# A change to a kernel

A Trainium2 kernel in raw Bass. Each change is traced through the code before it is run; then its result is given, and at the end why.

## The inputs

The reference program's inputs, by name, type and shape:

~~~text
x: float32 [8, 128, 512]
itok_B_2_6: int32 [8]
itok_Bx16_0_63: int32 [8, 16]
itok_B_207_1644: int32 [8]
condB_codebook: float32 [8]
itok_B_3_7: int32 [8]
L0_cond_W_gate: float32 [1376, 512]
L0_cond_W_up: float32 [1376, 512]
L0_cond_W_down: float32 [512, 1376]
L0_cond_A_gate: float32 [1, 16, 16, 512]
L0_cond_B_gate: float32 [1, 16, 1376, 16]
L0_cond_A_up: float32 [1, 16, 16, 512]
L0_cond_B_up: float32 [1, 16, 1376, 16]
L0_cond_A_down: float32 [1, 16, 16, 1376]
L0_cond_B_down: float32 [1, 16, 512, 16]
L1_cond_Wq: float32 [4096, 512]
L1_cond_Wk: float32 [1024, 512]
L1_cond_Wv: float32 [1024, 512]
L1_cond_Wo: float32 [512, 4096]
L1_cond_q_norm_w: float32 [128]
L1_cond_k_norm_w: float32 [128]
L1_cond_k_cache: float32 [64, 32, 8, 128]
L1_cond_v_cache: float32 [64, 32, 8, 128]
L2_cond_weight: float32 [512, 512]
L2_cond_scale_log: float32 [512, 4, 1]
L2_cond_lora_A: float32 [64, 512]
L2_cond_lora_B: float32 [512, 64]
L3_cond_weight: float32 [8, 512, 512]
~~~

## The kernel

This version passes the check below. Parts that the changes do not touch are left out, as marked.

~~~python
from contextlib import ExitStack
import numpy as np
import concourse.bass as bass
from concourse import mybir
F32 = mybir.dt.float32
F32R = mybir.dt.float32r
BF16 = mybir.dt.bfloat16
I32 = mybir.dt.int32
ALU = mybir.AluOpType
ACT = mybir.ActivationFunctionType
AX_X = mybir.AxisListType.X
P = 128
B, T, HID = 8, 128, 512
# ... lines 14 to 21 left out
D, HQ, HK = 128, 32, 8
REP = HQ // HK
NPP, PSIZE = 16, 32
L = NPP * PSIZE
LC = L // P
KEYS = L + T
KC = KEYS // P
SPLIT = KEYS // 2
QW = REP * D
QKV = QW + 2 * D
UNITS = HK * B
# ... lines 33 to 45 left out
class Unit:
    def __init__(self, turn, k):
        self.turn, self.k = turn, k
    def __add__(self, n):
        return Unit(self.turn, self.k + n)
    def exists(self):
        return self.turn is not None or 0 <= self.k < UNITS
    @property
    def seq(self):
        return self.k % B
    @property
    def head(self):
        return self.k // B if self.turn is None else self.turn + self.k // B
    def count(self, per, n):
        return self.k * per + n if self.turn is None else self.turn * (B * per) + (self.k * per + n)
    def heads(self, per, n):
        return (self.k // B) * per + n if self.turn is None else self.turn * per + ((self.k // B) * per + n)
def run_steps(engine, step):
    for k in (-1, 0, 1):
        step(Unit(None, k))
    with engine.Fori(0, HK - 1) as turn:
        for k in range(2, 2 + B):
            step(Unit(turn, k))
    for k in range(UNITS - B + 2, UNITS + 2):
        step(Unit(None, k))
# ... lines 71 to 76 stand in the diff
    ctx = ExitStack()
    with ctx:
        def dram(name, shape):
            return nc.dram_tensor(name, shape, F32, kind="Internal").ap()
        def sem(name):
            return ctx.enter_context(nc.semaphore(name))
        def keep(name, shape, dt=F32):
            return ctx.enter_context(nc.sbuf_tensor(name, shape, dt))
        k_pages = dram("k_pages", (B, L, HK, D))
        v_pages = dram("v_pages", (B, L, HK, D))
# ... lines 87 to 89 left out
        ring0 = ctx.enter_context(nc.psum_tensor("ring0", [P, 512], F32))
        ring1 = ctx.enter_context(nc.psum_tensor("ring1", [P, 512], F32))
        o_ps = ctx.enter_context(nc.psum_tensor("o_ps", [P, 512], F32))
        proj_ps = ctx.enter_context(nc.psum_tensor("proj_ps", [P, 512], F32))
        score_ps = [sc0, sc1]
        ring = [ring0, ring1]
# ... lines 96 to 101 left out
        ident = keep("ident", [P, P])
        half_neg = keep("half_neg", [P, 8])
        idx = keep("idx", [1, B * NPP + 2 * B], I32)
        l0 = ExitStack()
        def l0_sb(name, shape, dt=F32):
            return l0.enter_context(nc.sbuf_tensor(name, shape, dt))
# ... lines 108 to 129 left out
        nw = l0_sb("nw", [P, 3, D])
        l0.close()
        l1 = ExitStack()
        def l1_sb(name, shape, dt=F32):
            return l1.enter_context(nc.sbuf_tensor(name, shape, dt))
        xh = l1_sb("xh", [P, B, C, T], F32R)
        xl = l1_sb("xl", [P, B, C, T], F32R)
# ... lines 137 to 144 stand in the diff
        k_sb = l1_sb("k_sb", [P, D])
        sq_q = l1_sb("sq_q", [P, QW])
        sq_k = l1_sb("sq_k", [P, D])
        q_cos = l1_sb("q_cos", [P, QW])
        q_sin = l1_sb("q_sin", [P, QW])
        k_cos = l1_sb("k_cos", [P, D])
        k_sin = l1_sb("k_sin", [P, D])
        qTh = l1_sb("qTh", [P, 2, QW], F32R)
# ... lines 153 to 161 stand in the diff
        rstd = l1_sb("rstd", [P, 2, 8])
        top = l1_sb("top", [P, 8])
        bias = l1_sb("bias", [P, 8])
        total = l1_sb("total", [P, 8])
        inv = l1_sb("inv", [P, 8])
        l1.close()
        l2 = ExitStack()
        def l2_sb(name, shape, dt=F32):
            return l2.enter_context(nc.sbuf_tensor(name, shape, dt))
# ... lines 171 to 173 left out
        x3T = l2_sb("x3T", [P, 2, C, T])
        l2.close()
        names = """idx_in x_in xT_in xT_in2 lbg_in2 lbu_in2 lag_in lau_in lad_in lbg_in lbu_in lbd_in wd_in l2_in code_in nw_in len_in
# ... lines 177 to 192 stand in the diff
        @block.sync
        def _(sp):
            def load(dst, src, s):
                sp.dma_start(dst, src).then_inc(s, 16)
# ... lines 197 to 200 left out
            sp.wait_ge(S["idx_in"], 48)
            def adapter(b):
                return sp.value_load(idx[0:1, B * NPP + b:B * NPP + b + 1], min_val=0, max_val=15)
# ... lines 204 to 225 left out
            for b in range(B):
                for j in range(NPP):
                    n = b * NPP + j
                    pg = sp.value_load(idx[0:1, n:n + 1], min_val=0, max_val=63)
                    for src, dst in (("k_cache", k_pages), ("v_cache", v_pages)):
                        load(dst[b, j * PSIZE:(j + 1) * PSIZE, :, :].rearrange("s h d -> s (h d)"),
                             ins[src][bass.ds(pg, 1), :, :, :].rearrange("a s h d -> (a s) (h d)"), page_in[b])
# ... lines 233 to 247 stand in the diff
                             ).then_inc(stage_in[c % 2], 16)
            def load_wo(u, h):
                sp.dma_start(stage[:, h % 2, 0:HID],
                             ins["WoT"][bass.ds(u.head, 1), :, h, :].rearrange("a p n -> (a p) n")
                             ).then_inc(stage_in[h % 2], 16)
            def step(u):
                if u.k == -1:
                    first = u + 1
                    sp.wait_ge(S["down"], B)
# ... lines 257 to 273 stand in the diff
                        load_wqkv(u + 3, c)
                if u.seq == 6 and (u + 2).exists():
                    for c in range(2, C):
                        sp.wait_ge(S["wqkv_l"], (u + 2).heads(C, c - 1))
                        load_wqkv(u + 2, c)
                    for h in range(2):
                        sp.wait_ge(S["wqkv_l"], (u + 2).heads(C, h + 3))
                        load_wo(u + 2, h)
                if u.seq == 1 and u.k > 1 and u.exists():
                    for h in range(2, REP):
                        sp.wait_ge(S["wo_l"], u.heads(REP, h - 1))
                        load_wo(u, h)
            run_steps(sp, step)
            sp.wait_ge(S["kv_done"], UNITS)
            load(w2[:, :, :], w2_dram, S["w2_loaded"])
            for b in range(B):
                if b >= 2:
                    sp.wait_ge(S["l3_done"], b - 1)
                a = sp.value_load(idx[0:1, B * NPP + B + b:B * NPP + B + b + 1], min_val=0, max_val=7)
                load(w3[:, b % 2, :, :], ins["W3T"][bass.ds(a, 1), :, :, :].rearrange("a p c n -> (a p) c n"), w3_load[b % 2])
            for b in range(B):
                sp.wait_ge(S["x4_added"], b + 1)
                load(out[b, :, :], x_sb[:, b, :], S["stored"])
            sp.wait_ge(S["stored"], 16 * B)
        @block.gpsimd
        def _(pool):
            pool.memset(ident[:, :], 0.0).then_inc(S["ident_set"], 1)
# ... lines 301 to 311 left out
            pool.memset(half_neg[:, :], -0.5).then_inc(S["const_set"], 1)
            pool.iota(pos_i[:, :], pattern=[[0, B]], base=0, channel_multiplier=1).then_inc(S["iota_set"], 1)
            pool.iota(key_i[:, :], pattern=[[1, L]], base=0, channel_multiplier=0).then_inc(S["iota_set"], 1)
# ... lines 315 to 318 left out
            pool.dma_start(nw[:, 2, 0:D // 2], ins["inv_freq"].partition_broadcast(P)).then_inc(S["nw_in"], 16)
# ... lines 320 to 333 left out
            for j in range(HALF):
                r = slice(j * RANK, (j + 1) * RANK)
                n = B * NPP + HALF + j
# ... lines 337 to 351 stand in the diff
                    pool.tensor_tensor(
# ... lines 353 to 364 stand in the diff
                for s in range(2):
                    pool.tensor_tensor(k_sin[:, s * 64:(s + 1) * 64], k_sb[:, (1 - s) * 64:(2 - s) * 64],
                                       rope_tab[:, 3, b, s * 64:(s + 1) * 64], ALU.mult).then_inc(S["ksin"], 1)
                pool.wait_ge(S["k_var"], n.count(1, 1))
                if n.turn is not None or n.k >= 2:
# ... lines 370 to 375 stand in the diff
        def _(act_e):
            act_e.wait_ge(S["ang_ready"], 2)
            for n in range(2):
                act_e.activation(prep[:, 4 + n, :], prep[:, 2 + n, :], ACT.Sin).then_inc(S["sin_ready"], 1)
            def group_scale(g):
# ... lines 381 to 383 left out
                act_e.activation(prep[:, 2, :], ring[1][:, :], ACT.Copy).then_inc(S["delta_copied"], 1)
                act_e.wait_ge(S["w2_in"], 32 * (g + 1))
                act_e.activation(prep[:, 1, :], prep[:, 1, :], ACT.Exp).then_inc(S["scale_exp"], 1)
            for hf in range(2):
                for m in range(FC):
# ... lines 389 to 392 left out
                    act_e.activation(e_sb[0:rows(m), n % 2, :], gate_ps[n % 2][0:rows(m), :], ACT.Exp,
                                     scale=-1.0).then_inc(S["exp_g"], 1)
                    if hf == 0 and m % 2 == 0 and m < 2 * C:
                        group_scale(m // 2)
            for b in range(B):
                act_e.wait_ge(S["x1T"], b + 1)
                act_e.activation(xh[:, b, :, :], ring[b % 2][:, :].rearrange("p (c t) -> p c t", c=C),
                                 ACT.Copy).then_inc(S["x1h"], 1)
            def split_wqkv(u, c):
                if c < 2 and (u.turn is not None or u.k >= B):
                    act_e.wait_ge(S["kv_done"], (u).count(1, 0))
                act_e.wait_ge(stage_in[c % 2], staged(u, "in", c))
                act_e.activation(wh[:, c, :], stage[:, c % 2, :], ACT.Copy).then_inc(S["wqkv_h"], 1)
            def split_wo(u, h):
                if h < 1 and (u.turn is not None or u.k >= B):
                    act_e.wait_ge(S["y"], u.count(1, -1))
                act_e.wait_ge(stage_in[h % 2], staged(u, "out", h))
# ... lines 410 to 449 stand in the diff
                    if after:
# ... lines 451 to 468 stand in the diff
                        act_e.wait_ge(S["kcos"], u.count(1, 1))
                        act_e.wait_ge(S["ksin"], u.count(2, 2))
# ... lines 471 to 491 stand in the diff
                    act_e.wait_ge(S["knT"], n.count(1, 1))
                    act_e.activation(kTh[:, n.k % 2, L:KEYS], ring[1][:, 0:T], ACT.Copy).then_inc(S["knh"], 1)
                if u.seq == 6 and (u + 2).exists():
                    for c in (0, 1):
                        split_wqkv(u + 2, c)
            run_steps(act_e, step)
            for b in range(B):
# ... lines 499 to 501 left out
                act_e.activation(x2T[:, b % 2, :, :], ring[0][:, :].rearrange("p (c t) -> p c t", c=C),
                                 ACT.Copy).then_inc(S["x2T_copied"], 1)
# ... lines 504 to 506 left out
                act_e.activation(x3T[:, b % 2, :, :], ring[1][:, :].rearrange("p (c t) -> p c t", c=C),
                                 ACT.Copy).then_inc(S["x3T_copied"], 1)
        @block.tensor
        def _(pe):
            mm = nc.tensor.matmul
            pe.wait_ge(S["ident_set"], 2)
            pe.wait_ge(S["l2_in"], 32)
            def delta(g):
                if g:
                    pe.wait_ge(S["delta_copied"], g)
                mm(ring[1][:, :], l2a[:, g * P:(g + 1) * P], l2b[:, :], start=True, stop=True).then_inc(S["delta"], 1)
            for hf in range(2):
# ... lines 519 to 557 left out
                for j in range(HALF):
# ... lines 559 to 566 left out
                    mm(down_ps[b % 2], tb[:, 2, ts], lbd[:, hf, :], start=False, stop=True).then_inc(S["down"], 1)
# ... lines 568 to 589 left out
            def scores(u, h):
                hs = slice(h * D, (h + 1) * D)
                par = u.k % 2
                if h == 0:
                    for name in ("qh", "ql", "kch", "kcl", "knh", "knl"):
                        pe.wait_ge(S[name], u.count(1, 1))
                if h >= 2:
                    pe.wait_ge(S["topped"], u.count(REP, h - 1))
                elif u.turn is not None or u.k >= 1:
                    pe.wait_ge(S["topped"], u.count(REP, h - 1))
                for s in range(2):
                    ks = slice(s * SPLIT, (s + 1) * SPLIT)
                    for k, (a, w) in enumerate(((qTh, kTh), (qTh, kTl), (qTl, kTh))):
                        i = mm(score_ps[h % 2][:, s, 0:SPLIT], a[:, par, hs], w[:, par, ks], start=k == 0, stop=k == 2)
# ... lines 604 to 628 stand in the diff
                pe.wait_ge(S["oh"], pp.count(1, 1))
# ... lines 630 to 636 stand in the diff
                    pe.wait_ge(S["wo_h"], pp.heads(REP, REP))
                    pe.wait_ge(S["wo_l"], pp.heads(REP, REP))
                k = 0
                for h in range(REP):
                    hs = slice(h * D, (h + 1) * D)
                    for a, w in ((oTh, woh), (oTh, wol), (oTl, woh)):
                        i = mm(proj_ps[:, :], a[:, hs], w[:, h, :], start=k == 0, stop=k == 3 * REP - 1)
# ... lines 644 to 668 stand in the diff
            def step(u):
                n, p, pp = u + 1, u + -1, u + -2
                if u.exists():
                    scores(u, 0)
                if p.exists():
                    transpose_p(p, 0)
# ... lines 675 to 680 stand in the diff
                    if pp.exists():
# ... lines 682 to 712 stand in the diff
                if b >= 1:
                    pe.wait_ge(S["x4_added"], b)
                for c in range(C):
                    i = mm(down_ps[1], x3T[:, b % 2, c, :], w3[:, b % 2, c, :], start=c == 0, stop=c == C - 1)
                i.then_inc(S["l3_done"], 1)
            def turn_x(b, slot, name, waits):
                for w, v in waits:
                    pe.wait_ge(S[w], v)
# ... lines 721 to 727 stand in the diff
                pe.wait_ge(S["x2T_copied"], b + 1)
                if b >= 1:
                    pe.wait_ge(S["x3_added"], b)
                for c in range(C):
                    i = mm(down_ps[0], x2T[:, b % 2, c, :], w2[:, c, :], start=c == 0, stop=c == C - 1)
# ... lines 733 to 742 left out
        def _(dve):
# ... lines 744 to 783 left out
            for n in range(2):
                v.tensor_tensor(rope_tab[:, 2 * n, :, 0:64], cos, wide(n, 0), ALU.mult)
                v.tensor_tensor(rope_tab[:, 2 * n, :, 64:128], cos, wide(n, 1), ALU.mult).then_inc(S["rope_ready"], 1)
                v.tensor_tensor(rope_tab[:, 2 * n + 1, :, 64:128], sin, wide(n, 0), ALU.mult)
                v.scalar_tensor_tensor(rope_tab[:, 2 * n + 1, :, 0:64], sin, -1.0, wide(n, 1),
                                       ALU.mult, ALU.mult).then_inc(S["rope_ready"], 1)
# ... lines 790 to 797 left out
            def weight2(g):
                w, scale, delta, tmp, norm = (prep[:, n, :] for n in range(5))
# ... lines 800 to 817 left out
                v.tensor_tensor(w, tmp, delta, ALU.add).then_inc(S["w2_ready"], 1)
            dve.wait_ge(S["blk_set"], 3)
            for hf in range(2):
                dve.wait_ge(S["t_gate"], hf + 1)
                v.tensor_tensor(tb[:, 0, :], ring[0][0:LR, :], blk[:, :], ALU.mult).then_inc(S["tb_gate"], 1)
                dve.wait_ge(S["t_up"], hf + 1)
                v.tensor_tensor(tb[:, 1, :], ring[1][0:LR, :], blk[:, :], ALU.mult).then_inc(S["tb_up"], 1)
                for m in range(FC):
# ... lines 826 to 829 left out
                    v.tensor_scalar(e, e, 1.0, None, ALU.add).then_inc(S["inv_g"], 1)
                    dve.wait_ge(S["inv_g"], 2 * n + 1)
                    v.reciprocal(r_sb[0:r, :], e).then_inc(S["inv_g"], 1)
                    dve.wait_ge(S["inv_g"], 2 * n + 2)
                    v.tensor_tensor(e, gate_ps[n % 2][0:r, :], r_sb[0:r, :], ALU.mult).then_inc(S["gated"], 1)
# ... lines 835 to 838 left out
                    v.tensor_tensor(act[0:r, m, :], e, up_ps[n % 2][0:r, :], ALU.mult).then_inc(S["act_set"], 1)
# ... lines 840 to 842 left out
                v.tensor_tensor(tb[:, 2, :], ring[0][0:LR, :], blk[:, :], ALU.mult).then_inc(S["tb_down"], 1)
                if hf == 0:
                    dve.wait_ge(S["x_in"], 16)
                for j in range(HALF):
                    b = hf * HALF + j
                    dve.wait_ge(S["down"], b + 1)
                    v.tensor_tensor(x_sb[:, b, :], x_sb[:, b, :], down_ps[b % 2], ALU.add).then_inc(S["x1_added"], 1)
            for b in range(B):
                dve.wait_ge(S["x1h"], b + 1)
                v.tensor_tensor(xl[:, b, :, :], ring[b % 2][:, :].rearrange("p (c t) -> p c t", c=C),
                                xh[:, b, :, :].bitcast(F32), ALU.subtract).then_inc(S["x1l"], 1)
            def split_wqkv(u, c):
                dve.wait_ge(S["wqkv_h"], u.heads(C, c + 1))
                v.tensor_tensor(wl[:, c, :], stage[:, c % 2, :], wh[:, c, :].bitcast(F32), ALU.subtract
                                ).then_inc(S["wqkv_l"], 1)
            def split_wo(u, h):
                dve.wait_ge(S["wo_h"], u.heads(REP, h + 1))
                v.tensor_tensor(wol[:, h, :], stage[:, h % 2, 0:HID], woh[:, h, :].bitcast(F32), ALU.subtract
# ... lines 861 to 870 stand in the diff
                                       accum_out=top[:, h:h + 1]).then_inc(S["topped"], 1)
                dve.wait_ge(S["topped"], u.count(REP, h + 1))
                if h == 0:
                    dve.wait_ge(S["q_pow"], u.count(1, 1))
                if u.turn is not None or u.k >= 1:
# ... lines 876 to 889 stand in the diff
                    for c in range(C):
                        split_wqkv(n, c)
                    for h in range(REP):
                        split_wo(n, h)
                elif u.seq == 7 and n.exists():
                    for c in (2, 3):
                        split_wqkv(n, c)
                if pp.exists():
                    dve.wait_ge(S["oh"], pp.count(1, 1))
# ... lines 899 to 911 stand in the diff
                        dve.wait_ge(S["qT"], n.count(1, 0))
                    v.tensor_tensor(q_cos[:, :].rearrange("p (h d) -> p h d", h=REP),
# ... lines 914 to 919 stand in the diff
                    v.tensor_reduce(var[:, par, 0:REP], sq_q[:, :].rearrange("p (h d) -> p h d", h=REP), AX_X, ALU.add
                                    ).then_inc(S["q_ss"], 1)
# ... lines 922 to 938 stand in the diff
                    v.tensor_tensor(k_cos[:, :], k_sb[:, :], rope_tab[:, 2, n.seq, :], ALU.mult).then_inc(S["kcos"], 1)
                    dve.wait_ge(S["k_sq"], n.count(1, 1))
                    if n.turn is not None or n.k >= 2:
                        dve.wait_ge(S["k_pow"], n.count(1, -1))
                    v.tensor_reduce(var[:, par, REP:REP + 1], sq_k[:, :], AX_X, ALU.add).then_inc(S["k_ss"], 1)
# ... lines 944 to 972 stand in the diff
            run_steps(dve, step)
            def add3(b):
                dve.wait_ge(S["l2_done"], b + 1)
                v.tensor_tensor(x_sb[:, b, :], x_sb[:, b, :], down_ps[0], ALU.add).then_inc(S["x3_added"], 1)
            def add4(b):
                dve.wait_ge(S["l3_done"], b + 1)
                dve.wait_ge(S["x3_added"], b + 1)
                v.tensor_tensor(x_sb[:, b, :], x_sb[:, b, :], down_ps[1], ALU.add).then_inc(S["x4_added"], 1)
            dve.wait_ge(S["y_added"], UNITS)
# ... lines 982 to 986 left out
def kernel(**inputs):
# ... lines 988 to 999 left out
    wq = g["L1_cond_Wq"].T.reshape(HID, HK, QW)
    wk = g["L1_cond_Wk"].T.reshape(HID, HK, D)
    wv = g["L1_cond_Wv"].T.reshape(HID, HK, D)
    arrays = {
        "x": g["x"],
        "xT": blocks(g["x"].reshape(B * T, HID).T),
        "pages": g["itok_Bx16_0_63"],
        "ad0": g["itok_B_2_6"],
# ... lines 1008 to 1014 stand in the diff
        "AgT": lora_in(g["L0_cond_A_gate"]),
        "AuT": lora_in(g["L0_cond_A_up"]),
# ... lines 1017 to 1021 left out
        "Wqkv": blocks(_np.concatenate([wq, wk, wv], axis=2).transpose(1, 0, 2)),
        "WoT": g["L1_cond_Wo"].T.reshape(HK, REP, D, HID).transpose(0, 2, 1, 3),
# ... lines 1024 to 1041 left out
~~~

## The check

Each version is built for the chip and then run in the instruction-level simulator with its race detector on. The run must end, and the outputs must be finite and agree with the reference within bounds. A version can fail by a data race, a semaphore race, a deadlock, NaN or inf, wrong values, a read of memory that it has not written, or a refusal by the build. The simulator fills memory that was never written with NaN and refuses most reads of bytes that still belong to an earlier tile.

## Change 1, to the kernel above

~~~diff
--- before.py
+++ after.py
@@ -71,6 +71,8 @@
 def staged(u, kind, c):
     n = c // 2 + 1 + (2 if kind == "out" else 0)
     return u.heads(4 * 16, 16 * n)
+def p_slot(u, h):
+    return 2 * (u.k % 2) + h if h < 2 else 2 + h
 def rows(m):
     return P if m < FC - 1 else FTAIL
 def cond_resid_kernel(nc, ins, out):
@@ -137,8 +139,12 @@
         wh = l1_sb("wh", [P, C, QKV], F32R)
         wl = l1_sb("wl", [P, C, QKV], F32R)
         stage = l1_sb("stage", [P, 2, QKV])
-        k_raw = l1_sb("k_raw", [P, 2, LC, D])
-        v_sb = l1_sb("v_sb", [P, 4, KC, D])
+        k_raw = l1_sb("k_raw", [P, LC, D])
+        v_raw = l1_sb("v_raw", [P, LC, D])
+        vh = l1_sb("vh", [P, 2, LC, D], F32R)
+        vl = l1_sb("vl", [P, 2, LC, D], F32R)
+        vnh = l1_sb("vnh", [P, 4, D], F32R)
+        vnl = l1_sb("vnl", [P, 4, D], F32R)
         woh = l1_sb("woh", [P, REP, HID], F32R)
         wol = l1_sb("wol", [P, REP, HID], F32R)
         q_sb = l1_sb("q_sb", [P, QW])
@@ -153,9 +159,9 @@
         qTl = l1_sb("qTl", [P, 2, QW], F32R)
         kTh = l1_sb("kTh", [P, 2, KEYS], F32R)
         kTl = l1_sb("kTl", [P, 2, KEYS], F32R)
-        s_sb = l1_sb("s_sb", [P, 2, KEYS])
-        p_sb = l1_sb("p_sb", [P, 2, REP, KEYS])
-        pT = l1_sb("pT", [P, KC, QW])
+        p_sb = l1_sb("p_sb", [P, 6, KEYS])
+        pTh = l1_sb("pTh", [P, KC, QW], F32R)
+        pTl = l1_sb("pTl", [P, KC, QW], F32R)
         oTh = l1_sb("oTh", [P, QW], F32R)
         oTl = l1_sb("oTl", [P, QW], F32R)
         var = l1_sb("var", [P, 2, 8])
@@ -177,16 +183,17 @@
         ident_set iota_set blk_set const_set w2_put w2_in w2_ready delta delta_copied scale_exp w2_loaded
         t_gate t_up tb_gate tb_up gate_up exp_g inv_g gated act_set t_down tb_down down x1_added
         step_done ang_ready sin_ready rope_ready mask_ready x1T x1h x1l wqkv_h wqkv_l wo_h wo_l
-        q_done kv_done q_copied k_copied v_copied q_sq k_sq q_ss k_ss q_var k_var q_pow k_pow
+        q_done kv_done q_copied k_copied q_sq k_sq q_ss k_ss q_var k_var q_pow k_pow
         qcos qsin qrope kcos ksin ksum krope kcT qT knT kch qh knh kcl ql knl
-        score max_begun topped biased exped inverted normed pt pt_copied pv oh ol y y_added
+        score max_begun topped biased exped inverted normed_v normed_s pt pth ptl pv
+        vh_set vl_set vnh_set vnl_set oh ol y y_added
         x2T_done x2T_copied l2_done x3_added x3T_done x3T_copied l3_done x4_added stored""".split()
         S = {n: sem(n) for n in names}
         w_in = [sem(f"w_in_{n}") for n in range(8)]
         page_in = [sem(f"page_in_{b}") for b in range(B)]
         stage_in = [sem(f"stage_in_{n}") for n in range(2)]
-        k_load = [sem(f"k_load_{n}") for n in range(2)]
-        v_load = [sem(f"v_load_{n}") for n in range(4)]
+        k_load = sem("k_load")
+        v_load = sem("v_load")
         w3_load = [sem(f"w3_load_{n}") for n in range(2)]
         block = ctx.enter_context(nc.Block())
         FQ = F // 4
@@ -233,15 +240,16 @@
             def of_head(pages, u):
                 v = pages[u.seq, :, :, :].rearrange("(c p) h d -> p c (h d)", p=P)
                 return v[:, :, bass.ds(u.head * D, D)]
-            def load_kv(u):
+            def load_k(u):
                 if u.turn is None and u.k < B or u.turn is not None:
                     sp.wait_ge(page_in[u.seq], 2 * NPP * 16)
-                if u.turn is not None or u.k >= 2:
-                    sp.wait_ge(S["kcT"], (u + -2).count(1, 1))
-                sp.dma_start(k_raw[:, u.k % 2, :, :], of_head(k_pages, u)).then_inc(k_load[u.k % 2], 16)
-                if u.turn is not None or u.k >= 4:
-                    sp.wait_ge(S["pv"], (u + -4).count(1, 1))
-                sp.dma_start(v_sb[:, u.k % 4, 0:LC, :], of_head(v_pages, u)).then_inc(v_load[u.k % 4], 16)
+                if u.turn is not None or u.k >= 1:
+                    sp.wait_ge(S["kcT"], u.count(1, 0))
+                sp.dma_start(k_raw[:, :, :], of_head(k_pages, u)).then_inc(k_load, 16)
+            def load_v(u):
+                if u.turn is not None or u.k >= 1:
+                    sp.wait_ge(S["vl_set"], u.count(1, 0))
+                sp.dma_start(v_raw[:, :, :], of_head(v_pages, u)).then_inc(v_load, 16)
             def load_wqkv(u, c):
                 sp.dma_start(stage[:, c % 2, :],
                              ins["Wqkv"][bass.ds(u.head, 1), :, c, :].rearrange("a p n -> (a p) n")
@@ -257,17 +265,20 @@
                     sp.wait_ge(S["w2_put"], 16 * C)
                     for c in range(2):
                         load_wqkv(first, c)
-                    for n in (0, 1):
-                        load_kv(first + n)
+                    load_k(first)
                     for c in range(2, C):
                         sp.wait_ge(S["wqkv_l"], c - 1)
                         load_wqkv(first, c)
                     for h in range(REP):
                         sp.wait_ge(S["wqkv_l" if h < 2 else "wo_l"], h + 3 if h < 2 else h - 1)
                         load_wo(first, h)
+                    load_v(first)
+                    load_k(first + 1)
                     return
+                if (u + 1).exists():
+                    load_v(u + 1)
                 if (u + 2).exists():
-                    load_kv(u + 2)
+                    load_k(u + 2)
                 if u.seq == 5 and (u + 3).exists():
                     for c in range(2):
                         sp.wait_ge(S["wo_l"], u.heads(REP, c + 3))
@@ -337,15 +348,21 @@
                 a = pool.value_load(idx[0:1, n:n + 1], min_val=0, max_val=15)
                 pool.dma_start(lbg[r, :], ins["BgT"][bass.ds(a, 1), :, :].rearrange("a r f -> (a r) f")).then_inc(S["lbg_in2"], 16)
                 pool.dma_start(lbu[r, :], ins["BuT"][bass.ds(a, 1), :, :].rearrange("a r f -> (a r) f")).then_inc(S["lbu_in2"], 16)
+            def split_v(u):
+                pool.wait_ge(S["vh_set"], u.count(1, 1))
+                pool.tensor_tensor(vl[:, u.k % 2, :, :], v_raw[:, :, :], vh[:, u.k % 2, :, :].bitcast(F32), ALU.subtract
+                                   ).then_inc(S["vl_set"], 1)
             def step(u):
                 n = u + 1
                 if not n.exists():
+                    if u.exists():
+                        split_v(u)
                     return
                 later = n.turn is not None or n.k > 0
                 b = n.seq
+                if u.exists():
+                    split_v(u)
                 pool.wait_ge(S["q_copied"], n.count(1, 1))
-                if later:
-                    pool.wait_ge(S["qrope"], u.count(1, 1))
                 src = q_sb[:, :].rearrange("p (h s d) -> p h s d", h=REP, s=2)
                 dst = q_sin[:, :].rearrange("p (h s d) -> p h s d", h=REP, s=2)
                 for s in range(2):
@@ -353,12 +370,9 @@
                         dst[:, :, s, :], src[:, :, 1 - s, :],
                         rope_tab[:, 1, b, s * 64:(s + 1) * 64].unsqueeze(1).to_broadcast([P, REP, 64]),
                         ALU.mult).then_inc(S["qsin"], 1)
-                pool.wait_ge(S["q_var"], n.count(1, 1))
-                if n.turn is not None or n.k >= 2:
-                    pool.wait_ge(S["exped"], (n + -2).count(REP, REP))
-                    pool.wait_ge(S["biased"], (n + -2).count(REP, REP))
-                pool.tensor_tensor(rstd[:, n.k % 2, 0:REP], var[:, n.k % 2, 0:REP], half_neg[:, 0:REP],
-                                   ALU.pow).then_inc(S["q_pow"], 1)
+                pool.wait_ge(S["qsin"], n.count(2, 2))
+                pool.wait_ge(S["qcos"], n.count(1, 1))
+                pool.tensor_tensor(q_cos[:, :], q_cos[:, :], q_sin[:, :], ALU.add).then_inc(S["qrope"], 1)
                 pool.wait_ge(S["k_copied"], n.count(1, 1))
                 if later:
                     pool.wait_ge(S["ksum"], u.count(1, 1))
@@ -370,6 +384,12 @@
                     pool.wait_ge(S["krope"], (n + -2).count(1, 1))
                 pool.tensor_tensor(rstd[:, n.k % 2, REP:REP + 1], var[:, n.k % 2, REP:REP + 1], half_neg[:, 0:1],
                                    ALU.pow).then_inc(S["k_pow"], 1)
+                pool.wait_ge(S["q_var"], n.count(1, 1))
+                if n.turn is not None or n.k >= 2:
+                    pool.wait_ge(S["exped"], (n + -2).count(REP, REP))
+                    pool.wait_ge(S["biased"], (n + -2).count(REP, REP))
+                pool.tensor_tensor(rstd[:, n.k % 2, 0:REP], var[:, n.k % 2, 0:REP], half_neg[:, 0:REP],
+                                   ALU.pow).then_inc(S["q_pow"], 1)
             pool.wait_ge(S["const_set"], 1)
             run_steps(pool, step)
         @block.scalar
@@ -410,40 +430,49 @@
                 act_e.activation(woh[:, h, :], stage[:, h % 2, 0:HID], ACT.Copy).then_inc(S["wo_h"], 1)
             def exp(u, h):
                 act_e.wait_ge(S["biased"], u.count(REP, h + 1))
-                if h == 0 and (u.turn is not None or u.k >= 2):
-                    act_e.wait_ge(S["pt"], (u + -2).count(KC, KC))
                 if h == 0 and (u.turn is not None or u.k >= 1):
-                    act_e.wait_ge(S["inverted"], (u + -1).count(REP, REP))
-                act_e.activation(p_sb[:, u.k % 2, h, :], s_sb[:, h % 2, :], ACT.Exp, bias=bias[:, h:h + 1],
+                    act_e.wait_ge(S["inverted"], u.count(REP, 0))
+                act_e.activation(p_sb[:, p_slot(u, h), :], p_sb[:, p_slot(u, h), :], ACT.Exp, bias=bias[:, h:h + 1],
                                  scale=rstd[:, u.k % 2, h:h + 1], accum_out=total[:, h:h + 1]
                                  ).then_inc(S["exped"], 1)
-            def copy_pt(u, c):
+            def normalise(u, h):
+                act_e.wait_ge(S["inverted"], u.count(REP, h + 1))
+                act_e.activation(p_sb[:, p_slot(u, h), :], p_sb[:, p_slot(u, h), :], ACT.Copy,
+                                 scale=inv[:, h:h + 1]).then_inc(S["normed_s"], 1)
+            def high_pt(u, c):
                 act_e.wait_ge(S["pt"], u.count(KC, c + 1))
                 if c == 0 and (u.turn is not None or u.k >= 1):
                     act_e.wait_ge(S["pv"], u.count(1, 0))
-                act_e.activation(pT[:, c, :], ring[c % 2][:, :], ACT.Copy).then_inc(S["pt_copied"], 1)
+                act_e.activation(pTh[:, c, :], ring[c % 2][:, :], ACT.Copy).then_inc(S["pth"], 1)
             def step(u):
                 n, p, pp = u + 1, u + -1, u + -2
                 after = n.turn is not None or n.k > 0
-                if u.seq == 7 and n.exists():
-                    for c in (2, 3):
-                        if u.k >= 0:
-                            split_wqkv(n, c)
                 if u.k == -1:
                     for c in range(C):
                         split_wqkv(n, c)
                     for h in range(REP):
                         split_wo(n, h)
+                elif u.seq == 7 and n.exists():
+                    for c in (2, 3):
+                        split_wqkv(n, c)
                 if pp.exists():
                     act_e.wait_ge(S["pv"], pp.count(1, 1))
                     if pp.turn is not None or pp.k > 0:
                         act_e.wait_ge(S["y"], pp.count(1, 0))
                     act_e.activation(oTh[:, :], o_ps[:, :], ACT.Copy).then_inc(S["oh"], 1)
                 if p.exists():
-                    copy_pt(p, 0)
-                    copy_pt(p, 1)
-                if u.exists():
+                    high_pt(p, 0)
+                    high_pt(p, 1)
+                if u.exists():
+                    act_e.wait_ge(v_load, u.count(16, 16))
+                    if u.turn is not None or u.k >= 2:
+                        act_e.wait_ge(S["pv"], u.count(1, -1))
+                    act_e.activation(vh[:, u.k % 2, :, :], v_raw[:, :, :], ACT.Copy).then_inc(S["vh_set"], 1)
                     exp(u, 0)
+                if p.exists():
+                    high_pt(p, 2)
+                    high_pt(p, 3)
+                if u.exists():
                     exp(u, 1)
                 if n.exists():
                     act_e.wait_ge(S["q_done"], n.count(1, 1))
@@ -451,18 +480,24 @@
                         act_e.wait_ge(S["qcos"], u.count(1, 1))
                         act_e.wait_ge(S["qsin"], u.count(2, 2))
                     act_e.activation(q_sb[:, :], proj_ps[:, :], ACT.Copy).then_inc(S["q_copied"], 1)
-                if p.exists():
-                    copy_pt(p, 2)
+                if u.exists():
+                    normalise(u, 1)
+                if p.exists():
+                    high_pt(p, 4)
                 if n.exists():
                     act_e.wait_ge(S["q_copied"], n.count(1, 1))
                     if after:
                         act_e.wait_ge(S["q_ss"], u.count(1, 1))
                     act_e.activation(sq_q[:, :], q_sb[:, :], ACT.Square).then_inc(S["q_sq"], 1)
+                    if n.turn is not None or n.k >= 2:
+                        act_e.wait_ge(S["score"], (n + -2).count(REP, REP))
+                    act_e.wait_ge(S["kcT"], n.count(1, 1))
+                    act_e.activation(kTh[:, n.k % 2, 0:L], ring[1][:, :], ACT.Copy).then_inc(S["kch"], 1)
+                if u.exists():
+                    exp(u, 2)
                 if u.seq == 1 and u.k > 1 and u.exists():
                     for h in range(REP):
                         split_wo(u, h)
-                if u.exists():
-                    exp(u, 2)
                 if n.exists():
                     act_e.wait_ge(S["kv_done"], n.count(1, 1))
                     if after:
@@ -471,21 +506,14 @@
                     act_e.activation(k_sb[:, :], proj_ps[:, 0:D], ACT.Copy).then_inc(S["k_copied"], 1)
                     if n.turn is not None or n.k >= 4:
                         act_e.wait_ge(S["pv"], (n + -4).count(1, 1))
-                    act_e.activation(v_sb[:, n.k % 4, LC, :], proj_ps[:, D:2 * D], ACT.Copy).then_inc(S["v_copied"], 1)
+                    act_e.activation(vnh[:, n.k % 4, :], proj_ps[:, D:2 * D], ACT.Copy).then_inc(S["vnh_set"], 1)
                     act_e.wait_ge(S["k_copied"], n.count(1, 1))
                     if after:
                         act_e.wait_ge(S["k_ss"], u.count(1, 1))
                     act_e.activation(sq_k[:, :], k_sb[:, :], ACT.Square).then_inc(S["k_sq"], 1)
-                if p.exists():
-                    copy_pt(p, 3)
-                    copy_pt(p, 4)
-                if n.exists():
-                    if n.turn is not None or n.k >= 2:
-                        act_e.wait_ge(S["score"], (n + -2).count(REP, REP))
-                    act_e.wait_ge(S["kcT"], n.count(1, 1))
-                    act_e.activation(kTh[:, n.k % 2, 0:L], ring[1][:, :], ACT.Copy).then_inc(S["kch"], 1)
                 if u.exists():
                     exp(u, 3)
+                    normalise(u, 2)
                 if n.exists():
                     act_e.wait_ge(S["qT"], n.count(1, 1))
                     act_e.activation(qTh[:, n.k % 2, :], ring[0][:, :], ACT.Copy).then_inc(S["qh"], 1)
@@ -604,25 +632,31 @@
                 i.then_inc(S["score"], 1)
             def transpose_p(p, c):
                 if c == 0:
-                    pe.wait_ge(S["normed"], p.count(REP, REP))
+                    pe.wait_ge(S["normed_v"], p.count(2, 2))
+                    pe.wait_ge(S["normed_s"], p.count(2, 2))
                     if (p + 1).exists():
                         pe.wait_ge(S["ql"], (p + 1).count(1, 1))
                 elif c == 1:
                     if (p + 1).exists():
                         pe.wait_ge(S["knl"], (p + 1).count(1, 1))
                 else:
-                    pe.wait_ge(S["pt_copied"], p.count(KC, c - 1))
+                    pe.wait_ge(S["ptl"], p.count(KC, c - 1))
                 for h in range(REP):
-                    i = nc.tensor.transpose(ring[c % 2][:, h * P:(h + 1) * P], p_sb[:, p.k % 2, h, c * P:(c + 1) * P], ident[:, :])
+                    i = nc.tensor.transpose(ring[c % 2][:, h * P:(h + 1) * P], p_sb[:, p_slot(p, h), c * P:(c + 1) * P], ident[:, :])
                 i.then_inc(S["pt"], 1)
             def attend(p, c):
-                pe.wait_ge(S["pt_copied"], p.count(KC, c + 1))
+                pe.wait_ge(S["ptl"], p.count(KC, c + 1))
                 if c == 0:
-                    pe.wait_ge(v_load[p.k % 4], 16 * (p.k // 4 + 1) if p.turn is None else p.turn * 32 + 16 * (p.k // 4 + 1))
-                    pe.wait_ge(S["v_copied"], p.count(1, 1))
+                    pe.wait_ge(S["vl_set"], p.count(1, 1))
+                    pe.wait_ge(S["vnl_set"], p.count(1, 1))
                     if p.turn is not None or p.k >= 1:
                         pe.wait_ge(S["ol"], p.count(1, 0))
-                i = mm(o_ps[:, :], v_sb[:, p.k % 4, c, :], pT[:, c, :], start=c == 0, stop=c == KC - 1)
+                if c < LC:
+                    high, low = vh[:, p.k % 2, c, :], vl[:, p.k % 2, c, :]
+                else:
+                    high, low = vnh[:, p.k % 4, :], vnl[:, p.k % 4, :]
+                for k, (a, w) in enumerate(((high, pTh), (high, pTl), (low, pTh))):
+                    i = mm(o_ps[:, :], a, w[:, c, :], start=c == 0 and k == 0, stop=c == KC - 1 and k == 2)
                 if c == KC - 1:
                     i.then_inc(S["pv"], 1)
             def output(pp):
@@ -630,7 +664,7 @@
                 pe.wait_ge(S["ol"], pp.count(1, 1))
                 if (pp + 2).exists():
                     pe.wait_ge(S["k_copied"], (pp + 2).count(1, 1))
-                    pe.wait_ge(S["v_copied"], (pp + 2).count(1, 1))
+                    pe.wait_ge(S["vnl_set"], (pp + 2).count(1, 1))
                 else:
                     pe.wait_ge(S["y_added"], pp.count(1, 0))
                 if pp.seq == 0:
@@ -644,25 +678,26 @@
                         k += 1
                 i.then_inc(S["y"], 1)
             def transpose_keys(n):
-                pe.wait_ge(k_load[n.k % 2], 16 * (n.k // 2 + 1) if n.turn is None else n.turn * 64 + 16 * (n.k // 2 + 1))
+                pe.wait_ge(k_load, n.count(16, 16))
                 if (n + -2).exists():
-                    pe.wait_ge(S["pt_copied"], (n + -2).count(KC, 4))
+                    pe.wait_ge(S["ptl"], (n + -2).count(KC, 4))
                 elif n.k == 0:
                     pe.wait_ge(S["x1l"], B)
                 else:
                     pe.wait_ge(S["knl"], (n + -1).count(1, 1))
                 for c in range(LC):
-                    i = nc.tensor.transpose(ring[1][:, c * P:(c + 1) * P], k_raw[:, n.k % 2, c, :], ident[:, :])
+                    i = nc.tensor.transpose(ring[1][:, c * P:(c + 1) * P], k_raw[:, c, :], ident[:, :])
                 i.then_inc(S["kcT"], 1)
-            def transpose_new(n):
+            def transpose_queries(n):
                 pe.wait_ge(S["qrope"], n.count(1, 1))
                 if (n + -2).exists():
-                    pe.wait_ge(S["pt_copied"], (n + -2).count(KC, 5))
+                    pe.wait_ge(S["ptl"], (n + -2).count(KC, 5))
                 elif n.k == 1:
                     pe.wait_ge(S["ql"], 1)
                 for h in range(REP):
                     i = nc.tensor.transpose(ring[0][:, h * P:(h + 1) * P], q_cos[:, h * P:(h + 1) * P], ident[:, :])
                 i.then_inc(S["qT"], 1)
+            def transpose_new(n):
                 pe.wait_ge(S["krope"], n.count(1, 1))
                 pe.wait_ge(S["kcl"], n.count(1, 1))
                 nc.tensor.transpose(ring[1][:, 0:P], k_cos[:, :], ident[:, :]).then_inc(S["knT"], 1)
@@ -675,6 +710,9 @@
                     transpose_p(p, 1)
                 if pp.exists():
                     output(pp)
+                if p.exists():
+                    transpose_p(p, 2)
+                    transpose_p(p, 3)
                 if u.exists():
                     scores(u, 1)
                 if n.exists():
@@ -682,31 +720,34 @@
                         pe.wait_ge(S["y_added"], pp.count(1, 1))
                     elif u.exists():
                         pe.wait_ge(S["k_copied"], u.count(1, 1))
-                        pe.wait_ge(S["v_copied"], u.count(1, 1))
+                        pe.wait_ge(S["vnl_set"], u.count(1, 1))
                     else:
                         pe.wait_ge(S["x1_added"], B)
                     project(n, 0, QW, "q_done")
                 if p.exists():
-                    attend(p, 0)
-                    transpose_p(p, 2)
+                    transpose_p(p, 4)
+                if n.exists():
+                    transpose_keys(n)
                 if u.exists():
                     scores(u, 2)
                 if n.exists():
                     pe.wait_ge(S["q_copied"], n.count(1, 1))
                     project(n, QW, 2 * D, "kv_done")
                 if p.exists():
+                    attend(p, 0)
+                if u.exists():
+                    scores(u, 3)
+                if p.exists():
                     attend(p, 1)
-                    transpose_p(p, 3)
-                    transpose_p(p, 4)
-                if n.exists():
-                    transpose_keys(n)
-                if u.exists():
-                    scores(u, 3)
+                if n.exists():
+                    transpose_queries(n)
+                if p.exists():
+                    attend(p, 2)
                 if n.exists():
                     transpose_new(n)
                 if p.exists():
-                    for c in range(2, KC):
-                        attend(p, c)
+                    attend(p, 3)
+                    attend(p, 4)
             run_steps(pe, step)
             def layer3(b):
                 pe.wait_ge(w3_load[b % 2], 16 * (b // 2 + 1))
@@ -721,7 +762,7 @@
                 for c in range(C):
                     i = nc.tensor.transpose(ring[slot][:, c * P:(c + 1) * P], x_sb[:, b, c * P:(c + 1) * P], ident[:, :])
                 i.then_inc(S[name], 1)
-            pe.wait_ge(S["pt_copied"], UNITS * KC)
+            pe.wait_ge(S["ptl"], UNITS * KC)
             pe.wait_ge(S["w2_loaded"], 16)
             turn_x(0, 0, "x2T_done", (("y_added", UNITS),))
             for b in range(B):
@@ -861,10 +902,11 @@
                                 ).then_inc(S["wo_l"], 1)
             def mask_max(u, h):
                 dve.wait_ge(S["score"], u.count(REP, h + 1))
-                if u.turn is not None or u.k * REP + h >= 2:
-                    dve.wait_ge(S["exped"], u.count(REP, h - 1))
+                ago = 2 if h < 2 else 1
+                if u.turn is not None or u.k >= ago:
+                    dve.wait_ge(S["pt"], (u + -ago).count(KC, KC))
                 dve.sem_inc(S["max_begun"], 1)
-                v.tensor_tensor_reduce(out=s_sb[:, h % 2, :].rearrange("p (s k) -> p s k", s=2),
+                v.tensor_tensor_reduce(out=p_sb[:, p_slot(u, h), :].rearrange("p (s k) -> p s k", s=2),
                                        in0=score_ps[h % 2][:, :, 0:SPLIT],
                                        in1=mask[:, u.seq, :].rearrange("p (s k) -> p s k", s=2),
                                        scale=1.0, scalar=LOWEST, op0=ALU.add, op1=ALU.max,
@@ -876,14 +918,22 @@
                     dve.wait_ge(S["exped"], u.count(REP, h + 1 - REP))
                 v.tensor_scalar(bias[:, h:h + 1], top[:, h:h + 1], rstd[:, u.k % 2, h:h + 1], -1.0,
                                 ALU.mult, ALU.mult).then_inc(S["biased"], 1)
+            def invert(u, h):
+                dve.wait_ge(S["exped"], u.count(REP, h + 1))
+                if (h == 1 or h == 2) and (u.turn is not None or u.k >= 1):
+                    dve.wait_ge(S["normed_s"], u.count(2, h - 2))
+                v.reciprocal(inv[:, h:h + 1], total[:, h:h + 1]).then_inc(S["inverted"], 1)
             def normalise(u, h):
-                dve.wait_ge(S["exped"], u.count(REP, h + 1))
-                v.reciprocal(inv[:, h:h + 1], total[:, h:h + 1]).then_inc(S["inverted"], 1)
+                invert(u, h)
                 dve.wait_ge(S["inverted"], u.count(REP, h + 1))
-                v.tensor_scalar(p_sb[:, u.k % 2, h, :], p_sb[:, u.k % 2, h, :], inv[:, h:h + 1], None, ALU.mult
-                                ).then_inc(S["normed"], 1)
+                v.tensor_scalar(p_sb[:, p_slot(u, h), :], p_sb[:, p_slot(u, h), :], inv[:, h:h + 1], None, ALU.mult
+                                ).then_inc(S["normed_v"], 1)
+            def low_pt(u, c):
+                dve.wait_ge(S["pth"], u.count(KC, c + 1))
+                v.tensor_tensor(pTl[:, c, :], ring[c % 2][:, :], pTh[:, c, :].bitcast(F32), ALU.subtract
+                                ).then_inc(S["ptl"], 1)
             def step(u):
-                n, pp = u + 1, u + -2
+                n, p, pp = u + 1, u + -1, u + -2
                 after = n.turn is not None or n.k > 0
                 par = n.k % 2
                 if u.k == -1:
@@ -899,13 +949,20 @@
                     v.tensor_tensor(oTl[:, :], o_ps[:, :], oTh[:, :].bitcast(F32), ALU.subtract).then_inc(S["ol"], 1)
                 if u.exists():
                     mask_max(u, 0)
+                if p.exists():
+                    low_pt(p, 0)
+                    low_pt(p, 1)
+                if u.exists():
+                    normalise(u, 0)
                 if pp.exists():
                     dve.wait_ge(S["y"], pp.count(1, 1))
                     v.tensor_tensor(x_sb[:, pp.seq, :], x_sb[:, pp.seq, :], proj_ps[:, :], ALU.add
                                     ).then_inc(S["y_added"], 1)
+                if p.exists():
+                    low_pt(p, 2)
+                    low_pt(p, 3)
                 if u.exists():
                     mask_max(u, 1)
-                    normalise(u, 0)
                 if n.exists():
                     dve.wait_ge(S["q_copied"], n.count(1, 1))
                     if after:
@@ -914,6 +971,11 @@
                                     q_sb[:, :].rearrange("p (h d) -> p h d", h=REP),
                                     rope_tab[:, 0, n.seq, :].unsqueeze(1).to_broadcast([P, REP, D]),
                                     ALU.mult).then_inc(S["qcos"], 1)
+                if u.exists():
+                    invert(u, 1)
+                if p.exists():
+                    low_pt(p, 4)
+                if n.exists():
                     dve.wait_ge(S["q_sq"], n.count(1, 1))
                     if n.turn is not None or n.k >= 2:
                         dve.wait_ge(S["q_pow"], n.count(1, -1))
@@ -922,17 +984,15 @@
                     dve.wait_ge(S["q_ss"], n.count(1, 1))
                     v.tensor_scalar(var[:, par, 0:REP], var[:, par, 0:REP], 1.0 / D, EPS, ALU.mult, ALU.add
                                     ).then_inc(S["q_var"], 1)
-                if u.exists():
-                    normalise(u, 1)
+                    dve.wait_ge(S["kch"], n.count(1, 1))
+                    v.tensor_tensor(kTl[:, par, 0:L], ring[1][:, :], kTh[:, par, 0:L].bitcast(F32), ALU.subtract
+                                    ).then_inc(S["kcl"], 1)
+                if u.exists():
+                    mask_max(u, 2)
                 if u.seq == 1 and u.k > 1 and u.exists():
                     for h in range(REP):
                         split_wo(u, h)
-                if u.exists():
-                    mask_max(u, 2)
-                if n.exists():
-                    dve.wait_ge(S["qsin"], n.count(2, 2))
-                    dve.wait_ge(S["qcos"], n.count(1, 1))
-                    v.tensor_tensor(q_cos[:, :], q_cos[:, :], q_sin[:, :], ALU.add).then_inc(S["qrope"], 1)
+                if n.exists():
                     dve.wait_ge(S["k_copied"], n.count(1, 1))
                     if after:
                         dve.wait_ge(S["knT"], n.count(1, 0))
@@ -944,29 +1004,28 @@
                     dve.wait_ge(S["k_ss"], n.count(1, 1))
                     v.tensor_scalar(var[:, par, REP:REP + 1], var[:, par, REP:REP + 1], 1.0 / D, EPS, ALU.mult, ALU.add
                                     ).then_inc(S["k_var"], 1)
+                    dve.wait_ge(S["vnh_set"], n.count(1, 1))
+                    v.tensor_tensor(vnl[:, n.k % 4, :], proj_ps[:, D:2 * D], vnh[:, n.k % 4, :].bitcast(F32), ALU.subtract
+                                    ).then_inc(S["vnl_set"], 1)
+                if u.exists():
+                    invert(u, 2)
+                    mask_max(u, 3)
+                if n.exists():
                     dve.wait_ge(S["ksin"], n.count(2, 2))
                     v.tensor_tensor(k_cos[:, :], k_cos[:, :], k_sin[:, :], ALU.add).then_inc(S["ksum"], 1)
-                if u.exists():
-                    normalise(u, 2)
-                if n.exists():
                     dve.wait_ge(S["ksum"], n.count(1, 1))
                     dve.wait_ge(S["k_pow"], n.count(1, 1))
                     v.tensor_scalar(k_cos[:, :], k_cos[:, :], rstd[:, par, REP:REP + 1], None, ALU.mult
                                     ).then_inc(S["krope"], 1)
-                    dve.wait_ge(S["kch"], n.count(1, 1))
-                    v.tensor_tensor(kTl[:, par, 0:L], ring[1][:, :], kTh[:, par, 0:L].bitcast(F32), ALU.subtract
-                                    ).then_inc(S["kcl"], 1)
-                if u.exists():
-                    mask_max(u, 3)
-                if n.exists():
                     dve.wait_ge(S["qh"], n.count(1, 1))
                     v.tensor_tensor(qTl[:, par, :], ring[0][:, :], qTh[:, par, :].bitcast(F32), ALU.subtract
                                     ).then_inc(S["ql"], 1)
+                if u.exists():
+                    normalise(u, 3)
+                if n.exists():
                     dve.wait_ge(S["knh"], n.count(1, 1))
                     v.tensor_tensor(kTl[:, par, L:KEYS], ring[1][:, 0:T], kTh[:, par, L:KEYS].bitcast(F32), ALU.subtract
                                     ).then_inc(S["knl"], 1)
-                if u.exists():
-                    normalise(u, 3)
                 if u.seq == 6 and (u + 2).exists():
                     for c in (0, 1):
                         split_wqkv(u + 2, c)
@@ -1008,7 +1067,7 @@
         "ad3": g["itok_B_3_7"],
         "lens": g["itok_B_207_1644"],
         "code": g["condB_codebook"],
-        "inv_freq": (_np.float32(1.0) / _np.power(_np.float32(10000.0), _np.arange(0, D, 2, dtype=_np.float32) / _np.float32(D))),
+        "inv_freq": _np.float32(1.0) / _np.power(10000.0, _np.arange(0, D, 2) / D).astype(_np.float32),
         "WgT": blocks(g["L0_cond_W_gate"].T),
         "WuT": blocks(g["L0_cond_W_up"].T),
         "WdT": g["L0_cond_W_down"].T,
~~~

### Trace

1. Hunks in order.
- `p_slot`: six slots of `p_sb`.
- SBUF: single `k_raw`, `v_raw`; `vh`/`vl` two slots, `vnh`/`vnl` four; `s_sb` gone; `pT` becomes `pTh`/`pTl`.
- Semaphores: `v_copied`, `normed`, `pt_copied` give way to eight names; `k_load`, `v_load` become single.
- sync: `load_k`, `load_v` split and placed.
- gpsimd: `split_v`, `qrope`, `q_pow` after `k_pow`.
- scalar: in-place `exp`, `normalise` for heads 1 and 2, `high_pt`, `vh`, `vnh`, new order.
- tensor: three-term `attend`, new order, `transpose_queries`.
- vector: slot waits, `invert`, `low_pt`, `vnl`, new order.
- - host: the power in `inv_freq` in float64 and then cast.

2. Space. The replaced buffers were 4096+10240+5120+20480+10240 = 50176 bytes per partition. The new ones are 2048+2048+4096+4096+2048+2048+15360+10240+10240 = 52224, a growth of 2048. The l1 list sums to 165120. The persistent buffers on lines 96 to 101 are hidden, so the total cannot be formed. If `x_sb` and `rope_tab` are 16384 each and `mask` is bf16 at 10240, then with `ident`, `idx` and `half_neg` it is about 209248, under the roughly 212992 that the Trainium skill (SBUF page) gives as usable. The margin is small and unproved. Semaphores grow by 8-3-4 = 1.

3. Does the moved l1 layout land on live l0 bytes? `xh`, `xl`, `wh`, `wl`, `stage` end at 63488 before and after. `k_raw` and `v_raw` occupy 63488 to 67584, the old `k_raw` range, also written by this DMA queue after `sp.wait_ge(S["down"], B)` and `w2_put`. Later buffers are written by work that hangs on stage loads behind that same wait. The visible l2 tiles fit low in the region; line 171 to 173 sizes are hidden, but `w2`, `w3`, `x2T`, `x3T` at 8192+16384+4096+4096 would cover just `xh` and `xl`.

4. Can a load overwrite `k_raw` or `v_raw` early, or can its count mix two DMAs? `load_k(u)` waits `kcT >= u`, and `transpose_keys` had waited `k_load >= 16u`. `load_v(u)` waits `vl_set >= u`; `split_v` follows `vh_set`, which follows the full `v_load`. One DMA is in flight per semaphore. `load_v` has no `page_in` wait, but a `load_k` of the same sequence stands earlier on the queue and waits for all 512 counts of both caches. Unit 0: `load_k(first)`, then `load_v(first)`. Unit 1: `load_k(first + 1)` at k=-1, `load_v(1)` in step 0. Closed.

5. `p_sb` slots. Unit 0 has 0,1,4,5; unit 1 has 2,3,4,5; unit 2 has 0,1,4,5. Heads 0 and 1 wait `pt` of u-2 at KC; heads 2 and 3 wait `pt` of u-1. For u=1, h=2 that is `pt >= 5`, all of unit 0's transposes. In the loop k=2..9 and 8 is even, so `u.k % 2` keeps parity across turns. `exp` waits `biased`, which follows `topped`, so the in-place read is ordered. `transpose_p` needs `normed_v >= 2p+2` (heads 0, 3) and `normed_s >= 2p+2` (heads 1, 2). All six slots are guarded.

6. `inv` and `total`. `invert(u,1)` waits `normed_s >= 2u-1`, head 1 of the previous unit; h=2 waits 2u, its head 2. Heads 0 and 3 are read and rewritten on the vector queue alone, with the `topped` wait of `mask_max` between the read and the rewrite. `exp(u,0)` waits `inverted >= 4u`, so every `total` of u-1 has been consumed. Scalar `normalise` waits `inverted`, which itself followed `exped`, so the write of `exp` has landed.

7. Value buffers. `vh` slot u%2 waits `pv >= u-1`, units through u-2. `vl` follows `vh_set`. `vnh` slot n%4 waits `pv` of n-4. `vnl` reads `proj_ps` after `vnh_set`; `output` and the early `project` wait `vnl_set`, so tensor does not write that bank under the vector read. At pp=62, `pp+2` is absent, but output(61) already waited `vnl_set >= 64`. Where scalar and vector both read one result in `proj_ps`, `o_ps` or a ring, the two reads are ordered by the hi-to-lo semaphore, as the Trainium skill's PSUM page demands even for two reads of one bank.

8. Rings. `transpose_p` c=2,3,4 waits `ptl` 1,2,3: the earlier chunk in that bank. `transpose_keys(n)` on ring1 waits `ptl` 4 of u-1 (chunk 3); `transpose_queries` on ring0 waits 5 (chunk 4). Chunk 0 of the next unit waits `ql`, chunk 1 waits `knl`. For p=63 neither wait is issued; does low_pt(62,4) still read ring0? attend(62,4) already waited `ptl` 5 of unit 62 in step 63. Closed by that line.

9. `pTh(p)` waits `pv >= p`, and `pTl` follows `pth`. `attend` waits `ptl` per chunk, and for c=0 also `ol >= p`. `start` is set only for c=0, k=0 and other matmuls in between go to other banks, so the sum survives.

10. Deadlock, middle step u=10. Tensor: scores 0, pT 0,1, output, pT 2,3, scores 1, q project, pT 4, keys, scores 2. Vector low_pt 0,1 needs scalar high_pt 0,1, which need only those transposes. exp(u,0) needs mask_max(u,0), before low_pt. Vector `normalise(u,0)` needs exp 0; `y_added` frees the q project; low_pt 2,3 needs high_pt 2,3, after exp 0. mask_max 1 needs scores 1, behind pT 3, needing `ptl` 2. exp 1, q_copied, then scalar normalise 1 needs invert 1, which needs `qcos` and so the earlier q_copied. high_pt 4 comes next, low_pt 4 after invert 1. `kcT` needs `ptl` 4, available; then `kch`, `kcl`, mask_max 2, exp 2. No cycle.

11. Second half: `kv_done` needs `q_copied`; vector takes k and vnl, then invert 2 after exp 2, mask_max 3, giving exp 3 and scalar normalise 2. gpsimd gives `qrope` after `qcos`, then `k_pow` after `k_var`, then `q_pow`. `krope` precedes `ql`, and tensor's queries precede `transpose_new`. `q_pow(n)` is first needed in the next step's bias. No cycle.

12. Weight steps. At seq 1 scalar `split_wo` needs loads placed behind `load_k(u+2)`, hence `kcT(u+1)`; scalar already waited for that `kcT` before `kch`. At seq 6 the sync queue stalls on `wqkv_l` only after `load_v(u+1)` and `load_k(u+2)`, and the next step begins with the chunk 2, 3 splits. The `elif` keeps k=-1 (seq 7) from splitting twice. First and last: step 63 calls `split_v(63)` although n is absent; step 65 drains output(63).

13. `q_sin`: the wait on `qrope` of the previous unit is removed. Could `qsin(n)` overwrite it under that read? `q_copied(n)` follows `q_done(n)`, which tensor issued after waiting `qrope(u)` in `transpose_queries(u)`. Ordered. The in-place add waits both `qsin` and `qcos`; the next `qcos` waits `qT`.

14. Legality. gpsimd operands are all SBUF. `vl` is an F32R output of a gpsimd subtract; the Trainium skill does not say whether such a write is rounded as the builder wants. The scalar Copy takes a `[P,1]` scale, as the ScalarE page allows for ACTIVATE. The `attend` operands are F32R on both sides. `inv_freq` remains float32 and moves by a rounding.

15. Forecast: no fault found. The riskiest new access is mask_max writing slots 4 and 5, reused each unit, closed by `dve.wait_ge(S["pt"], (u + -ago).count(KC, KC))`. Residual doubt lies in the SBUF total and the gpsimd F32R write.

Verdict before the run: it passes the check (chance of passing: 82 in 100).

### Result

The version passed the check.

## Why change 1 passed

A near version deadlocked:

~~~text
DeadlockException: Deadlock detected!
simulate(): machine quiescent with 15 timeline(s) still parked — deadlock:
  Core 0: SP waits for PE, PE waits for SP.
  The program has branches, so an instruction said to be still to come may never run.
  Core 0: SP is stuck at I-2344 (DMACopy, kernel.py:248): kcT (Sem172) is 1 and must be >= 2. PE I-4979 (Matmult, kernel.py:690) would add 1, but comes 4 instructions after I-4975, where PE is stuck; 14 more instructions would add to it.
[cut]
~~~

From that version to this one:

~~~diff
--- before.py
+++ after.py
@@ -241,5 +241,5 @@
                 v = pages[u.seq, :, :, :].rearrange("(c p) h d -> p c (h d)", p=P)
                 return v[:, :, bass.ds(u.head * D, D)]
-            def load_kv(u):
+            def load_k(u):
                 if u.turn is None and u.k < B or u.turn is not None:
                     sp.wait_ge(page_in[u.seq], 2 * NPP * 16)
@@ -247,8 +247,5 @@
                     sp.wait_ge(S["kcT"], u.count(1, 0))
                 sp.dma_start(k_raw[:, :, :], of_head(k_pages, u)).then_inc(k_load, 16)
-                load_v(u + -1)
             def load_v(u):
-                if not u.exists():
-                    return
                 if u.turn is not None or u.k >= 1:
                     sp.wait_ge(S["vl_set"], u.count(1, 0))
@@ -269,5 +266,5 @@
                     for c in range(2):
                         load_wqkv(first, c)
-                    load_kv(first)
+                    load_k(first)
                     for c in range(2, C):
                         sp.wait_ge(S["wqkv_l"], c - 1)
@@ -276,9 +273,11 @@
                         sp.wait_ge(S["wqkv_l" if h < 2 else "wo_l"], h + 3 if h < 2 else h - 1)
                         load_wo(first, h)
+                    load_v(first)
+                    load_k(first + 1)
                     return
+                if (u + 1).exists():
+                    load_v(u + 1)
                 if (u + 2).exists():
-                    load_kv(u + 2)
-                elif (u + 1).exists():
-                    load_v(u + 1)
+                    load_k(u + 2)
                 if u.seq == 5 and (u + 3).exists():
                     for c in range(2):
~~~

The easiest place to break is the start of the load queue. `step` returns early at k = -1 and step 0 loads keys for unit 2, so unit 1's keys must be issued before that `return`. `load_k(first + 1)` does this, `load_v(first)` loads unit 0's values, and `load_v(u + 1)` loads the values of each later unit.

In the near version `load_kv(first)` loads unit 0's keys, and its `load_v(u + -1)` returns for unit -1. Step 0 then calls `load_kv(u + 2)`, unit 2. No `load_kv` call ever names unit 1, so unit 1's keys are never loaded. Unit 0's values, which that call would have fetched, are missing too.

The message shows SP at a DMA needing kcT >= 2 with kcT at 1, which is unit 2's key load. PE stands four instructions before the transpose that would add 1. Its wait is not named; likely it is `pe.wait_ge(k_load, n.count(16, 16))` for n = 1, 32 against a count of 16, since the message says PE waits for SP. The rule comes from the code: with one `k_raw`, each load waits for the previous unit's transposes, so skipping a unit stops the chain.

In this version `load_k(first + 1)` needs, besides its pages, only kcT >= 1, which unit 0 gives. The mid-run order closes too: `load_v(u)` follows `load_k(u)`, and, the page waits aside, each waits only for the unit before.

On a chip. No chip run of this version is shown, and a pass in the simulator leaves that open.

The trace in hindsight. The forecast was right. Step 4 decided it: it places unit 0's loads, then `load_k(first + 1)` at k = -1 and `load_v(1)` in step 0, of which the near version lacks `load_v(first)` and `load_k(first + 1)`. Steps 10 to 12 then find no cycle. Step 15 names the `p_sb` slot reuse as riskiest, whereas the near version's failure lay in the load prologue that step 4 had closed.

The pass settles the open space total of step 2 and the builder's acceptance of the gpsimd F32R write in step 14. Step 2's total assumed the sizes of `x_sb`, `rope_tab` and `mask`, and step 3 assumed `w2` and `w3`, whose lines are left out.

To carry over. When a double-buffered load becomes a single buffer gated on the previous unit's consumer, list which unit each prologue and first-step call loads, and check that every unit from 0 up is issued once before any load that waits on its consumer.
